# A change to a kernel

A Trainium2 kernel in raw Bass. Each change is traced through the code before it is run; then its result is given, and at the end why.

## The inputs

From the reference program:

~~~python
kernel_name = 'mk_macaron_d2_jaxref_r4_bed7a2'
~~~

The reference program's inputs, by name, type and shape:

~~~text
L0_attn_x: float32 [1, 4096, 256]
L0_attn_Wq: float32 [256, 256]
L0_attn_Wk: float32 [256, 256]
L0_attn_Wv: float32 [256, 256]
L0_attn_Wo: float32 [256, 256]
L0_attn_fmq_w: float32 [32, 32]
L0_attn_fmq_b: float32 [32]
L0_attn_fmk_w: float32 [32, 32]
L0_attn_fmk_b: float32 [32]
L0_attn_rms_w: float32 [32]
L0_ffn_router_w: float32 [8, 256]
L0_ffn_router_b: float32 [8]
L0_ffn_w_up: float32 [8, 512, 256]
L0_ffn_w_down: float32 [8, 256, 512]
L0_ffn_shared_w_up: float32 [1, 512, 256]
L0_ffn_shared_w_down: float32 [1, 256, 512]
L1_attn_Wqvk: float32 [256, 768]
L1_attn_Wo: float32 [256, 256]
L1_ffn_W_fc: float32 [1024, 256]
L1_ffn_W_proj: float32 [256, 1024]
~~~

## The kernel

This version passes the check below. Parts that the changes do not touch are left out, as marked.

~~~python
from contextlib import ExitStack
import concourse.bass as bass
from concourse import mybir
P = 128
D = 256
DC = D // P
EPS = 1e-5
F32 = mybir.dt.float32
F32R = mybir.dt.float32r
BF16 = mybir.dt.bfloat16
U32 = mybir.dt.uint32
ALU = mybir.AluOpType
ACT = mybir.ActivationFunctionType
AX_X = mybir.AxisListType.X
class Scope:
    def __init__(self, nc, ctx, stage):
        self.nc, self.ctx, self.stage = nc, ctx, stage
# ... lines 18 to 23 left out
    def sb(self, name, shape, dt=F32):
        return self.ctx.enter_context(self.nc.sbuf_tensor(f"{self.stage}_{name}", shape, dt))
    def ps(self, name, shape, dt=F32):
        return self.ctx.enter_context(self.nc.psum_tensor(f"{self.stage}_{name}", shape, dt))
    def sem(self, name):
        self.sems.append(self.nc.alloc_semaphore(name=f"{self.stage}_{name}"))
        return self.sems[-1]
BLOCK = 512
BLOCKS = 23
CONSTANTS = ("ident", "cols", "iota")
# ... lines 34 to 82 left out
def stage_norm(nc, core, stage, x1, x2, weights):
    T, x = core["T"], core["x"]
    RING = 4
    G = T // RING
    with ExitStack() as ctx:
        s = Scope(nc, ctx, stage)
# ... lines 89 to 96 left out
        def _(sp):
            for n, (dst, src, _, _) in enumerate(weights):
                sp.dma_start(dst[:, :], src).then_inc(weights_in[n], 16)
# ... lines 100 to 106 left out
        def tiles(eng, step):
            for k in range(RING):
                step(0, k, "first")
# ... lines 110 to 136 left out
        def _(pe):
            def transposes(t, k):
                pe.wait_ge(xn_ready, t + 1)
                for c in range(DC):
                    mm = pe.transpose(tr[k][:, c, :], xn[:, k, c * P:(c + 1) * P], core["ident"][:, :])
# ... lines 142 to 150 left out
def stage_route(nc, core, stage, x1, x2, xn, route, router, weights, load=None):
    T, x = core["T"], core["x"]
    RING = 4
    G = T // RING
    E = router["E"]
    with ExitStack() as ctx:
        s = Scope(nc, ctx, stage)
# ... lines 158 to 175 left out
        before = s.sb("before", [P, P])
# ... lines 177 to 179 left out
        slot = s.sb("slot", [P, 2, T])
        many = s.sb("many", [P, E, E])
        fills, base = s.sb("fills", [P, E]), s.sb("base", [P, E])
        ends = [s.sb(f"ends{k}", [P, 2 * E]) for k in range(2)]
# ... lines 184 to 201 left out
        def _(sp):
# ... lines 203 to 207 left out
            for n, (dst, src, _, _) in enumerate(weights):
                sp.dma_start(dst[:, :], src).then_inc(weights_in[n], 16)
# ... lines 210 to 216 left out
        def _(pool):
            for k in range(2):
                pool.memset(run[k][:, 0:T, :], 0.0).then_inc(cleared, 1)
                pool.memset(ends[k][:, 0:E], 0.0).then_inc(cleared, 1)
# ... lines 221 to 229 left out
        def _(dve):
# ... lines 231 to 291 left out
            dve.tensor_reduce(ends[0][:, E:2 * E], many[:, :, :], AX_X, ALU.add).then_inc(sstep, 1)
            n += 2
            for k, shift in enumerate((1, 2, 4)):
                a, b = ends[k % 2], ends[(k + 1) % 2]
# ... lines 296 to 299 left out
            dve.tensor_scalar(base[:, :], ends[1][:, E - 1:2 * E - 1], float(BLOCK), None, ALU.mult).then_inc(sstep, 1)
            dve.tensor_tensor(passed[:, :, :], iota[:, 0:BLOCKS].unsqueeze(2).broadcast_to([P, BLOCKS, E]),
                              ends[1][:, E:2 * E].unsqueeze(1).broadcast_to([P, BLOCKS, E]), ALU.is_ge).then_inc(sstep, 1)
# ... lines 303 to 311 left out
            for k in range(2):
                dve.tensor_reduce(slot[:, k, :], pick[:, k, :, :], AX_X, ALU.add).then_inc(sstep, 1)
            dve.tensor_copy(route["expert"][:, :], expert[:, 1, :]).then_inc(sstep, 1)
            dve.wait_ge(sstep, n + 10)
            dve.tensor_copy(route["slot"][:, :, :], slot[:, :, :]).then_inc(sstep, 1)
# ... lines 317 to 334 left out
        def _(pe):
            def transposes(t):
                pe.wait_ge(xn_ready, t + 1)
                for c in range(DC):
                    mm = pe.transpose(tr[t % RING][:, c, :], xn[:, t, c * P:(c + 1) * P], core["ident"][:, :])
# ... lines 340 to 347 left out
            def turn(n):
                for j in range(RING):
                    mm = pe.matmul(lgp[:, n * RING + j, :], lgT[:, j * P:(j + 1) * P], core["ident"][0:E, 0:E], start=True, stop=True)
                mm.then_inc(turned, 1)
# ... lines 352 to 356 left out
            for t in range(T):
# ... lines 358 to 360 left out
                if t % RING == RING - 1:
                    logits(t // RING)
                    if t >= RING:
                        pe.wait_ge(lgT_done, t // RING)
                        turn(t // RING - 1)
            pe.wait_ge(lgT_done, G)
            turn(G - 1)
# ... lines 368 to 374 left out
def stage_experts(nc, core, stage, x1, x2, xn, route, first_up, first_dn, up_dram, dn_dram, NE, gather):
    T, x = core["T"], core["x"]
    F = up_dram.shape[2] // DC
    FT = F // P
    TT = BLOCK // P
    G = T // TT
    N = BLOCK
    slots_x, slots_y = route["slots_x"], route["slots_y"]
    with ExitStack() as ctx:
        s = Scope(nc, ctx, stage)
# ... lines 385 to 431 left out
        def _(pool):
            for t in range(T):
                for k in range(2):
                    at = bass.IndirectOffsetOnAxis(ap=route["slot"][:, k, t:t + 1], axis=0)
                    pool.indirect_dma_start(slots_x[:, :], at, xn[:, t, :], None).then_inc(scattered, 16)
# ... lines 437 to 451 left out
            for t in range(T if gather else 0):
                if t >= RING:
                    pool.wait_ge(added, t - RING + 1)
                for k in range(2):
                    at = bass.IndirectOffsetOnAxis(ap=route["slot"][:, k, t:t + 1], axis=0)
                    pool.indirect_dma_start(y_in[t % RING][:, k, :], None, slots_y[:, :], at).then_inc(y_got[t % RING], 16)
        @block.tensor
        def _(pe):
            def ups(n, parts, first):
                for f in range(FT):
                    if not first:
# ... lines 463 to 475 left out
            def downs(n, first):
                for f in range(FT - 1):
                    pe.wait_ge(h_split, n * FT + f + 1)
                    for u in range(2):
                        if f == 0 and not first:
# ... lines 481 to 489 left out
            def transposes(j, k):
# ... lines 491 to 493 left out
                for c in range(DC):
                    for t in range(TT):
                        mm = pe.transpose(tr[c][:, t * P:(t + 1) * P], xr[k][:, t, c * P:(c + 1) * P], core["ident"][:, :])
                mm.then_inc(tr_done, 1)
            for g in range(G):
                at = slice(g * N, (g + 1) * N)
                v1, v2 = ([v[:, c, at] for c in range(DC)] for v in (x1, x2))
# ... lines 501 to 514 left out
        def _(act):
            def silus(n, first):
                for f in range(FT):
                    act.wait_ge(hp_ready, n * FT + f + 1)
                    if not first:
# ... lines 520 to 572 left out
def stage_spikes(nc, core, stage, x1, x2, fc, pj, out_dram=None):
    T, x = core["T"], core["x"]
    STEPS, BETA, THRESHOLD = 5, 0.9, 1.0
    F = fc[0].shape[1] // DC
    FT = F // P
    HT = 4
    TT = 4
    G = T // TT
    N = TT * P
    L = 2 + 3 * (STEPS - 1)
    with ExitStack() as ctx:
        s = Scope(nc, ctx, stage)
# ... lines 585 to 604 left out
        def _(pe):
            with pe.Fori(0, G) as g:
                for half in range(FT // HT):
                    for f in range(HT):
# ... lines 609 to 611 left out
                        for w, v in ((fc1, x1), (fc1, x2), (fc2, x1)):
                            for c in range(DC):
                                at = c * F + (half * HT + f) * P
                                mm = pe.matmul(hp[f][:, :], w[:, at:at + P], v[:, c, bass.ts(g, N)],
# ... lines 616 to 618 left out
                    for f in range(HT):
# ... lines 620 to 622 left out
                        at = (half * HT + f) * D
                        for t in range(TT):
                            for k, (a, b) in enumerate(((h1, pj1), (h1, pj2), (h2, pj1))):
                                mm = pe.matmul(yp[:, t, 0:D], a[:, f, t * P:(t + 1) * P], b[:, at:at + D],
# ... lines 627 to 630 left out
        def _(act):
            act.sem_inc(act_done, HT)
            act.sem_inc(relu_done, 2)
            act.sem_inc(y_ready, 1)
# ... lines 635 to 666 left out
        def _(dve):
            dve.sem_inc(h_split, HT)
            dve.sem_inc(h_used, HT)
            dve.sem_inc(y_free, 1)
            def first(g):
# ... lines 672 to 687 left out
            chain = [first]
            for k in range(1, STEPS):
                chain += [decay(y if k == 1 else mem), reset(y if k == 1 else mem), count]
            chain.append(add_to_x)
            def neuron_steps(g, todo):
# ... lines 693 to 696 left out
                if L - 1 in todo:
                    dve.wait_ge(neuron, g * L + L)
                    dve.sem_inc(y_free, 1)
            with dve.Fori(0, G) as i:
                neuron_steps(i, range(L))
def wait_if(eng, sem, value):
    if not isinstance(value, int) or value > 0:
        eng.wait_ge(sem, value)
def stage_linear_attention(nc, core, stage, ins, slots_y, slot, share):
# ... lines 706 to 709 left out
    with ExitStack() as ctx:
        s = Scope(nc, ctx, stage)
        RING, PART, AHEAD = 8, 4, 6
# ... lines 713 to 744 left out
        names = ("xn_ready", "tr_done", "xT_done", "q_ready", "k_ready", "v_ready", "q_done", "k_done", "v_done",
                 "kt_ready", "kt_done", "a_ready", "masked", "o_ready", "o_done", "sq_done", "S_done", "ss_done",
# ... lines 747 to 758 left out
        def _(sp):
            for dst, src in ((w_nat[0], ins["lwq"]), (w_nat[1], ins["lwk"]), (wv, ins["lwv"]), (wo_raw, ins["lwo"])):
                sp.dma_start(dst[:, :, :], src.rearrange("p (c n) -> p c n", c=DC)).then_inc(w_in, 16)
            for dst, src in ((b_raw[0], ins["lbq"]), (b_raw[1], ins["lbk"]), (rms, ins["lrms"]), (keep, ins["keep_kq"])):
                sp.dma_start(dst[:, :], src).then_inc(w_in, 16)
# ... lines 764 to 770 left out
        def _(pool):
            pool.memset(half_neg[:, :], -0.5).then_inc(half_set, 1)
            pool.wait_ge(half_set, 1)
            def gather(t):
                if t >= RING:
                    pool.wait_ge(added, t - RING + 1)
                for k in range(2):
                    at = bass.IndirectOffsetOnAxis(ap=slot[:, k, t:t + 1], axis=0)
                    pool.indirect_dma_start(y_in[t % RING][:, k, :], None, slots_y[:, :], at).then_inc(y_got[t % RING], 16)
            def part_rstd(q):
                at = slice(q * PART, (q + 1) * PART)
                pool.wait_ge(var_done, q + 1)
                pool.tensor_tensor(ln["rstd"][:, at], var[:, at], half_neg[:, 0:PART], ALU.pow).then_inc(rstd_done, 1)
# ... lines 784 to 795 left out
        def _(pe):
            pe.wait_ge(w_in, 16 * 8)
            pe.wait_ge(fm_in, 16 * 2 * 4)
            for n, dst in enumerate((qp, kp)):
                for c in range(DC):
                    for j in range(DC):
                        mm = pe.matmul(dst[:, c * DC + j, :], w_nat[n][:, j, c * P:(c + 1) * P], blocks[n][:, :],
# ... lines 803 to 805 left out
            def x_transposes(t, k):
                pe.wait_ge(m["xn_ready"], t + 1)
                wait_if(pe, m["v_done"], t)
                for c in range(DC):
                    mm = pe.transpose(trp[:, c, :], xn[:, k, c * P:(c + 1) * P], core["ident"][:, :])
                mm.then_inc(m["tr_done"], 1)
            def qk(t, k):
                pe.wait_ge(m["xT_done"], t + 1)
                for n, (dst, read, ready) in enumerate(((qp, "q_done", "q_ready"), (kp, "k_done", "k_ready"))):
                    wait_if(pe, m[read], t)
                    wf = w_feat[n][:, :, :, :, :].rearrange("p c h s e -> p c (h s e)")
                    for f in range(NP):
                        for c in range(DC):
                            mm = pe.matmul(dst[:, f, :], wf[:, c, f * P:(f + 1) * P], xT[:, k, c, :],
# ... lines 820 to 825 left out
            def k_transposes(t, k):
                pe.wait_ge(m["k_done"], t + 1)
                pe.wait_ge(m["S_done"], t * 2 + 2)
                for f in range(NP):
                    mm = pe.transpose(ktp[:, f, :], kf[:, k, f, :], core["ident"][:, :])
                mm.then_inc(m["kt_ready"], 1)
            def inside(t, k):
# ... lines 833 to 835 left out
                for f in range(NP):
                    for odd in range(2):
                        r = slice(DF * odd, DF * odd + DF)
                        mm = pe.matmul(ap[odd][:, f, :], kf[r, k, f, :], qf[r, k, f, :], start=True, stop=True)
                        if f == NP - 1:
                            mm.then_inc(m["a_ready"], 1)
# ... lines 842 to 857 left out
            def o_transposes(t, k):
                pe.wait_ge(m["on_done"], t + 1)
                wait_if(pe, m["x_done"], t)
                for c in range(DC):
                    mm = pe.transpose(oTp[:, c, :], on[:, k, c * P:(c + 1) * P], core["ident"][:, :])
# ... lines 863 to 872 left out
            def step(t, k, has_next, _):
                if has_next:
                    x_transposes(t + 1, 1 - k)
                inside(t, k)
                if has_next:
                    qk(t + 1, 1 - k)
                first = isinstance(t, int) and t == 0
                if not first:
                    o_transposes(t - 1, 1 - k)
                if has_next:
                    values(t + 1, 1 - k)
                outputs(t, k)
                if not first:
                    project(t - 1)
                if has_next:
# ... lines 888 to 892 left out
        def _(act):
# ... lines 894 to 919 left out
            def step(t, k, has_next, _):
                if has_next:
                    front(t + 1, 1 - k)
                o_out(t, k)
                if has_next:
# ... lines 925 to 927 left out
        def _(dve):
# ... lines 929 to 931 left out
            dve.sem_inc(m["S_done"], 1)
# ... lines 933 to 944 left out
            def part_var(q):
                at = slice(q * PART, (q + 1) * PART)
                mean_sum, mean_diff, dev_sum, diff_sq = (tmp[:, n, at] for n in range(4))
                dve.wait_ge(raw_done, (q + 1) * PART)
                dve.tensor_tensor(mean_sum, raw[:, at, 1], raw[:, at, 4], ALU.add).then_inc(ln_step, 1)
                dve.tensor_tensor(mean_diff, raw[:, at, 1], raw[:, at, 4], ALU.subtract).then_inc(ln_step, 1)
                dve.tensor_tensor(dev_sum, raw[:, at, 2], raw[:, at, 5], ALU.add).then_inc(ln_step, 1)
                dve.wait_ge(ln_step, 6 * q + 3)
                dve.tensor_scalar(ln["mean"][:, at], mean_sum, 0.5, None, ALU.mult).then_inc(ln_step, 1)
# ... lines 954 to 957 left out
                dve.tensor_tensor(var[:, at], dev_sum, diff_sq, ALU.add).then_inc(var_done, 1)
# ... lines 959 to 975 left out
            def mask(t, k):
                wait_if(dve, m["o_ready"], t - 1)
                for half in range(2):
                    dve.wait_ge(m["a_ready"], t * 2 + half + 1)
# ... lines 980 to 1005 left out
            def step(t, k, has_next, has_two):
                first = isinstance(t, int) and t == 0
# ... lines 1008 to 1010 left out
                if not first:
                    oT_out(t - 1)
                if has_next:
                    v_out(t + 1, 1 - k)
                add_S(t)
                if not first:
# ... lines 1017 to 1025 left out
def stage_softmax_attention(nc, core, stage, ins):
# ... lines 1027 to 1029 left out
    qk_parts = nc.dram_tensor(f"{stage}_qk_parts", (2, 2, H * HD, Tok), F32, kind="Internal").ap()
    with ExitStack() as ctx:
        s = Scope(nc, ctx, stage)
        o_all = s.sb("o_all", [P, T, H, HD])
        with ExitStack() as mid:
            sv = Scope(nc, mid, f"{stage}v")
            v = sv.sb("v", [P, T, H, HD])
            softmax_project(nc, core, f"{stage}p", ins, qk_parts, v, H, HD)
            softmax_heads(nc, core, f"{stage}h", ins, qk_parts, v, o_all, H, HD)
        softmax_output(nc, core, f"{stage}o", ins, o_all, H, HD)
def softmax_project(nc, core, stage, ins, qk_parts, v, H, HD):
    T, x = core["T"], core["x"]
    TT = 4
    G = T // TT
    N = TT * P
    with ExitStack() as ctx:
        s = Scope(nc, ctx, stage)
# ... lines 1047 to 1059 left out
        def groups(eng, step):
            step(0, 0, "first")
# ... lines 1062 to 1066 left out
        def _(sp):
            sp.dma_start(w[:, :, :], ins["swqvk"].rearrange("p (c n) -> p c n", c=DC)).then_inc(w_in, 16)
            with sp.Fori(0, G) as g:
                for j in range(4):
                    sp.wait_ge(m["part2"], g * 4 + (j + 1))
                    dst = qk_parts[j // 2, :, (j % 2) * P:(j % 2 + 1) * P, bass.ts(g, N)]
                    sp.dma_start(dst.rearrange("a p n -> p a n"), parts[j][:, :, :].bitcast(F32)).then_inc(stored[j], 16)
# ... lines 1074 to 1076 left out
        def _(pe):
            pe.wait_ge(w_in, 16)
            def transposes(t, k):
                pe.wait_ge(m["xn_ready"], t + 1)
                wait_if(pe, m["xT_done"], t - 1)
                for c in range(DC):
                    mm = pe.transpose(trp[k][:, c, :], xn[:, k, c * P:(c + 1) * P], core["ident"][:, :])
# ... lines 1084 to 1119 left out
                    wait_if(act, stored[j], g * 16)
                    act.activation(parts[j][:, 0, :], qp[j][:, :], ACT.Copy).then_inc(m["part1"], 1)
                    if position != "last":
                        xT_out(g * TT + (TT + j), j % 2, 1 - k, j)
            groups(act, step)
        @block.vector
        def _(dve):
            dve_stats(dve, x, T, ln)
            def normalise(t, k):
                wait_if(dve, m["tr_done"], t - 1)
                dve_normalise(dve, xn[:, k, :], x, ln, t).then_inc(m["xn_ready"], 1)
            for t in range(TT):
                normalise(t, t % 2)
            def step(g, k, position):
                if position != "last":
                    normalise(g * TT + TT, 0)
                for j in range(4):
                    n = g * 4 + j
                    dve.wait_ge(m["part1"], n + 1)
                    dve.tensor_tensor(parts[j][:, 1, :], qp[j][:, :], parts[j][:, 0, :].bitcast(F32),
                                      ALU.subtract).then_inc(m["part2"], 1)
                    if position != "last" and j < TT - 1:
                        normalise(g * TT + (TT + j + 1), (j + 1) % 2)
                for j in range(TT):
                    t = g * TT + j
                    dve.wait_ge(m["v_ready"], t + 1)
                    dve.tensor_copy(v[:, t, :, :], vp[j % 2][:, :, :]).then_inc(m["v_done"], 1)
            groups(dve, step)
def heads_plan(G, TG, LAG, LEAD):
    steps = [(g, kt) for g in range(G) for kt in range(TG * (g + 1))]
    NS, N = len(steps), TG * P
    tiles = [(t, c) for t in range(TG * G) for c in range(t // TG + 1)]
    ends = {g: max(i for i, s in enumerate(steps) if s[0] == g) for g in range(G)}
    full = 65 + 2 * N / 0.96
    def columns(g, kt):
        return N - max(0, kt - TG * g) * P
    def width(t, c):
        return min(N, (t + 1) * P - c * N)
    def reduce_cost(t, c):
        return 65 + 2 * width(t, c) / 0.96 + (320 if t % TG == TG - 1 and c == t // TG else 0)
    order = [(0, *i) for i in tiles[LEAD:]] + [(1, *i) for i in tiles[:LEAD]]
    total = sum(reduce_cost(t, c) for _, t, c in order)
    work = [330 + 204 + 330 * columns(*s) / N for s in steps]
# ... lines 1163 to 1169 stand in the diff
            cols = columns(g, kt)
            pe = max(pe, exp_end[-2])
            while True:
                started = slot_end[-2] <= pe
                late = n < NS and done < due[i] - 2 * full or i == NS - 1 and n < NS
                if late:
                    pe = max(pe, slot_end[-2])
# ... lines 1177 to 1186 stand in the diff
                    rel, t, c = order[n]
                    at[i].append((rel, "max", t, c))
# ... lines 1189 to 1196 stand in the diff
                slot_end.append(dve + 60)
            pe += 100 + 230 * cols / N + (110 if kt >= TG * g else 0)
            for h in range(2):
                act = max(act, pe + 200) + 55 + 0.86 * cols
                exp_end.append(act + 60)
            j = (i - LAG) % NS
            if (period or i >= LAG) and j in ends.values():
                act += 400
                outs.append((act + 300, period - (i < LAG), steps[j][0]))
            pe = max(pe, exp_end[-2 * LAG - 1]) + 107 + 427 * min(1, columns(*steps[j]) / (N // 2))
    return steps, [i[1:] for items in at for i in items if i[0] == 1], at, ends
def softmax_heads(nc, core, stage, ins, qk_parts, v, o_all, H, HD):
    T = core["T"]
    Tok = T * P
    PAIRS = H // 2
    TG = 4
    G = T // TG
    N = TG * P
    M = HD + 1
    KA, KS = 3 * HD, 3 * HD + 2
# ... lines 1217 to 1223 stand in the diff
    load_at = {6 + 10 * piece: piece for piece in range(PIECES)}
    def spans(step):
        g, kt = steps[step]
        lo = max(0, kt - TG * g) * P
        return [(qh, max(lo - qh * HN, 0)) for qh in range(2) if lo < (qh + 1) * HN]
    evict = {i: g for g, i in enumerate(group_end)}
    def ends_group(item):
        return item[1] == "max" and item[2] % TG == TG - 1 and item[3] == item[2] // TG
    DONE = (-1, "out", G - 1, 0)
    def takes(item):
        return 1
    def here(items, has_prev, has_next):
        return [i for i in items if (has_next or i[0] <= 0) and (has_prev or i[0] >= 0)]
    def ring(has_prev, has_next):
        place, n = {}, 0
        for items in at:
            for item in here(items, has_prev, has_next):
                place[item] = n
                n += takes(item) + (PAD if item == DONE else 0)
        return place, n
    PAD = 0
    PAD = -ring(True, True)[1] % A_RING
    places = {(hp, hn): ring(hp, hn)[0] for hp in (False, True) for hn in (False, True)}
    NPRO = sum(takes((0, *i)) for i in first)
    NB0, NB = ring(False, True)[1], ring(True, True)[1]
    def ring_base(pair):
        return NPRO if isinstance(pair, int) and pair == 0 else NPRO + (NB0 - NB) + pair * NB
    def ring_slot(pair, off):
        return (NPRO + off) % A_RING if isinstance(pair, int) and pair == 0 else (NPRO + NB0 + off) % A_RING
    def first_places():
        n = 0
        for item in first:
            yield n, item
            n += takes((0, *item))
    with ExitStack() as ctx:
        s = Scope(nc, ctx, stage)
        qs = [s.sb(f"qs{k}", [P, Tok], F32R) for k in range(2)]
        ks = [s.sb(f"ks{k}", [P, Tok], F32R) for k in range(2)]
        vh = [s.sb(f"vh{k}", [P, T, 2, M]) for k in range(2)]
        p = [s.sb(f"p{k}", [P, 2, N]) for k in range(P_RING)]
# ... lines 1264 to 1270 stand in the diff
        zero = s.sb("zero", [P, 1])
        op_sb = [s.sb(f"op_sb{k}", [P, HN]) for k in range(2)]
        og = [s.sb(f"og{k}", [P, TG, 2, M]) for k in range(2)]
        rden = [s.sb(f"rden{k}", [P, TG, 2, 1]) for k in range(2)]
        st = [s.ps(f"st{k}", [P, N]) for k in range(ST_RING)]
# ... lines 1276 to 1282 stand in the diff
        m = {n: s.sem(n) for n in names}
        block = ctx.enter_context(nc.Block())
        LOAD = 16 * 10 * PIECES
        LAST = ring_base(PAIRS - 1) + ring(True, False)[1]
        def pairs(eng, body):
            body(0, 0, 0, False, True)
            body(1, 1, 0, True, True)
            with eng.Fori(0, PAIRS // 2 - 2) as i:
                body(i * 2 + 2, 0, i + 1, True, True)
                body(i * 2 + 3, 1, i + 1, True, True)
            body(PAIRS - 2, 0, PAIRS // 2 - 1, True, True)
            body(PAIRS - 1, 1, PAIRS // 2 - 1, True, False)
        def low(g, kt):
            return max(0, kt - TG * g) * P
        @block.sync
        def _(sp):
            for n, name in enumerate(("hide_kq2", "hide_qk2", "ident2")):
                sp.dma_start(mask_raw[:, n, :, :], ins[name]).then_inc(mask_in, 16)
            def load(pair, k, piece):
                cols = slice(piece * N, (piece + 1) * N)
                for h in range(2):
                    rows = bass.ds((pair * 2 + h) * HD, HD)
                    b = 64 * h
                    for n, part in enumerate((0, 0, 1)):
                        sp.dma_start(qs[k][b + n * HD:b + (n + 1) * HD, cols].bitcast(F32), qk_parts[0, part, rows, cols]).then_inc(qk_in[k], 16)
# ... lines 1308 to 1325 stand in the diff
                        sp.wait_ge(m["s_ready"], pair * (2 * NS) + 2 * i)
# ... lines 1327 to 1334 stand in the diff
        def _(pool):
            for k in range(2):
                for h in range(2):
                    b = 64 * h + 2 * HD
                    pool.memset(ks[k][b:b + 32, :].bitcast(F32), 1.0).then_inc(ones_set, 1)
                    pool.wait_ge(ones_set, 2 * k + h + 1)
                pool.memset(vh[k][:, :, :, HD:M], 1.0).then_inc(m["vh_ready"], 1)
                pool.wait_ge(m["vh_ready"], k + 1)
            pool.memset(zeros[:, :], 0.0).then_inc(const_done, 1)
            pool.memset(zero[:, :], 0.0).then_inc(zero_set, 1)
            pool.wait_ge(zero_set, 1)
            def take_v(pair, k):
                if not (isinstance(pair, int) and pair < 2):
                    pool.wait_ge(m["pv_done"], pair * NS - NS)
                pool.tensor_tensor(vh[k][:, :, :, 0:HD], v[:, :, bass.ds(pair * 2, 2), :],
                                   zero[:, :].unsqueeze(2).unsqueeze(3).broadcast_to([P, T, 2, HD]), ALU.add).then_inc(m["vh_ready"], 1)
            def maxima_parts(pair, g):
                n = pair * G + g
                k = g % 2
                pool.wait_ge(m["neg_done"], n + 1)
                wait_if(pool, m_in, n * 32 - 32)
                pool.tensor_tensor(neg_parts[k][:, :, 0, :], neg[k][:, :, :],
                                   zero[:, :].unsqueeze(2).broadcast_to([P, 2, TG]), ALU.add).then_inc(m["part1_done"], 1)
                pool.wait_ge(m["part1_done"], n + 1)
                pool.tensor_tensor(neg_parts[k][:, :, 1, :], neg[k][:, :, :], neg_parts[k][:, :, 0, :].bitcast(F32),
                                   ALU.subtract).then_inc(m["parts_done"], 1)
            def normalise(pair, g, place):
                n = pair * G + g
                k = g % 2
                pool.wait_ge(m["a_free"], place + 1 + A_RING)
                pool.wait_ge(m["rden_done"], n + 1)
                pool.tensor_tensor(o_all[:, g * TG:(g + 1) * TG, bass.ds(pair * 2, 2), :], og[k][:, :, :, 0:HD],
                                   rden[k][:, :, :, :].broadcast_to([P, TG, 2, HD]), ALU.mult).then_inc(m["norm_done"], 1)
            pool.sem_inc(m["parts_done"], 2)
            pool.sem_inc(m["norm_done"], 2)
            take_v(0, 0)
            for n, item in first_places():
                if ends_group((0, *item)):
                    maxima_parts(0, item[1] // TG)
            def body(pair, k, half, has_prev, has_next):
                for i, items in enumerate(at):
                    for item in here(items, has_prev, has_next):
                        rel, kind, a, b = item
                        if ends_group(item):
                            maxima_parts(pair + rel, b)
                        if kind == "out":
                            normalise(pair + rel, a, ring_base(pair) + places[has_prev, has_next][item])
                    if has_next and i == group_end[3]:
                        take_v(pair + 1, 1 - k)
            pairs(pool, body)
            normalise(PAIRS - 1, G - 1, LAST)
        @block.tensor
        def _(pe):
            def product_a(pair, k, t, c, slot, h):
                width = min(N, (t + 1) * P - c * N)
                b = 64 * h
                return pe.matmul(ap[slot][:, h, 0:width], qs[k][b:b + KA, t * P:(t + 1) * P],
                                 ks[k][b:b + KA, c * N:c * N + width], start=True, stop=c != t // TG)
            def mask_a(t, c, slot):
                width = (t + 1) * P - c * N
                for half in range(2):
                    for h in range(2):
                        b = 64 * h
                        mm = pe.matmul(ap[slot][:, h, width - P:width], ident[b:b + 64, half, :],
                                       hide_qk[b:b + 64, half, :], start=False, stop=(half == 1))
                return mm
            def pass_a(pair, k, t, c, place, slot):
                pe.wait_ge(m["a_free"], place + 1)
                for h in range(2):
                    mm = product_a(pair, k, t, c, slot, h)
# ... lines 1405 to 1415 stand in the diff
                for j in range(2):
                    mm = pe.transpose(ap[slot][:, 0, j * P:(j + 1) * P], op_sb[g % 2][:, j * P:(j + 1) * P], core["ident"][:, :])
                mm.then_inc(m["a_ready"], count)
            def item_of(pair, k, item, place, slot):
# ... lines 1420 to 1427 stand in the diff
                g, kt = steps[i]
                lo = low(g, kt)
                diagonal = kt >= TG * g
                bank = [st[(2 * i + h) % ST_RING] for h in range(2)]
                if beside:
                    (rel, _, t, c), place, slot = beside
                    ka = (1 - k) if rel else k
                if kt == 0:
                    pe.wait_ge(m_in, pair * (32 * G) + 32 * (g + 1))
                for h in range(2):
                    b = 64 * h
                    pe.wait_ge(m["exp_done"], pair * (2 * NS) + 2 * i + 1 + h)
                    mm = pe.matmul(bank[h][:, lo:N], ks[k][b:b + KS, kt * P:(kt + 1) * P],
                                   qs[k][b:b + KS, g * N + lo:(g + 1) * N], start=True, stop=not diagonal)
                    if not diagonal:
                        mm.then_inc(m["s_ready"], 1)
                    if beside:
                        if h == 0:
                            pe.wait_ge(m["a_free"], place + 1)
                        mm_a = product_a(pair + rel, ka, t, c, slot, 1 - h)
                if diagonal:
                    for half in range(2):
                        for h in range(2):
                            b = 64 * h
                            mm = pe.matmul(bank[h][:, lo:lo + P], ident[b:b + 64, half, :], hide_kq[b:b + 64, half, :],
                                           start=False, stop=(half == 1))
                            if half == 1:
                                mm.then_inc(m["s_ready"], 1)
                if beside:
                    if c == t // TG:
                        mm_a = mask_a(t, c, slot)
                    mm_a.then_inc(m["a_ready"], 1)
            def values(pair, k, i):
                g, kt = steps[i]
                n = pair * G + g
                if i == 0:
                    pe.wait_ge(m["vh_ready"], pair + 3)
                if kt == 0:
                    wait_if(pe, m["op_out"], n)
                pe.wait_ge(m["exp_done"], pair * (2 * NS) + 2 * i + 5)
                for qh, lo in spans(i):
                    for h in range(2):
                        strip = 32 * (2 * h + qh)
                        mm = pe.matmul(op[strip:strip + M, lo:HN], vh[k][:, kt, h, :],
# ... lines 1472 to 1477 left out
            for n, item in first_places():
                item_of(0, 0, (0, *item), n, n % A_RING)
            def body(pair, k, half, has_prev, has_next):
                entered = False
                for i in range(NS):
                    items = here(at[i], has_prev, has_next)
                    if not entered and any(item[0] > 0 for item in items):
                        entered = True
                        pe.wait_ge(qk_in[1 - k], (half + 1 + k) * LOAD)
                    placed = [(item, ring_base(pair) + places[has_prev, has_next][item],
                               ring_slot(pair, places[has_prev, has_next][item])) for item in items]
                    paired = placed[:1] if items and items[0][1] == "max" else []
                    scores(pair, k, i, paired[0] if paired else None)
                    for item, place, slot in placed[len(paired):]:
                        item_of(pair, k, item, place, slot)
                    j = i - LAG
                    if j >= 0:
                        values(pair, k, j)
                    elif has_prev:
                        values(pair - 1, 1 - k, NS + j)
            pairs(pe, body)
            for j in range(NS - LAG, NS):
                values(PAIRS - 1, 1, j)
            gather(PAIRS - 1, G - 1, LAST, LAST % A_RING, 1)
        @block.scalar
        def _(act):
            act.wait_ge(mask_in, 48)
            for n, dst in enumerate((hide_kq, hide_qk, ident)):
                act.activation(dst[:, :, :], mask_raw[:, n, :, :], ACT.Copy).then_inc(const_done, 1)
            act.sem_inc(m["exp_done"], 3)
            act.wait_ge(m["op_zeroed"], 1)
            def exps(pair, k, i):
                g, kt = steps[i]
                lo = low(g, kt)
                act.wait_ge(m["s_ready"], pair * (2 * NS) + 2 * i + 1)
                wait_if(act, m["pv_done"], pair * NS + i + 1 - P_RING)
                for h in range(2):
                    if h:
                        act.wait_ge(m["s_ready"], pair * (2 * NS) + 2 * i + 2)
                    act.activation(p[i % P_RING][:, h, lo:N], st[(2 * i + h) % ST_RING][:, lo:N], ACT.Exp,
                                   scale=SCALE).then_inc(m["exp_done"], 1)
            def op_copy(pair, i, base, out):
                g = evict[i]
                act.wait_ge(m["pv_done"], pair * NS + i + 1)
                if g >= 2:
                    wait_if(act, m["a_ready"], base + out[0, "out", g - 2, 0] + 1)
                elif not (isinstance(pair, int) and pair == 0):
                    act.wait_ge(m["a_ready"], prev_out(pair, g))
                act.activation(op_sb[g % 2][:, :], op[:, :], ACT.Copy).then_inc(m["op_out"], 1)
            def prev_out(pair, g):
                if g == 1:
                    return ring_base(pair) + places[True, True][DONE] + 1
                first_pair = isinstance(pair, int) and pair == 1
                return ring_base(pair - 1) + places[not first_pair, True][0, "out", G - 2, 0] + 1
            def body(pair, k, half, has_prev, has_next):
                for i in range(NS):
                    exps(pair, k, i)
                    j = i - LAG
                    if j in evict:
                        op_copy(pair, j, ring_base(pair), places[has_prev, has_next])
                    elif has_prev and NS + j in evict:
                        first_pair = isinstance(pair, int) and pair == 1
                        op_copy(pair - 1, NS + j, ring_base(pair - 1), places[not first_pair, True])
            pairs(act, body)
            for j in range(NS - LAG, NS):
                if j in evict:
                    op_copy(PAIRS - 1, j, ring_base(PAIRS - 1), places[True, False])
        @block.vector
        def _(dve):
            dve.sem_inc(m["a_free"], A_RING)
            def reduce(pair, t, c, place, slot):
                width = min(N, (t + 1) * P - c * N)
                g = t // TG
                dve.wait_ge(m["a_ready"], place + 1)
                dve.reduce_max(top[g % 2][:, :, t % TG, c:c + 1], ap[slot][:, :, 0:width], AX_X).then_inc(m["a_free"], 1)
                if t % TG == TG - 1 and c == g:
                    dve.wait_ge(m["a_free"], place + 1 + A_RING)
# ... lines 1555 to 1564 stand in the diff
                def by_tile(tile):
                    return tile[:, :, :, :].rearrange("p (q j) h e -> p j h q e", j=2)
                dve.wait_ge(m["a_ready"], place + 1)
                dve.wait_ge(m["norm_done"], n + 1)
                dve.reciprocal(by_tile(rden[g % 2]), src[:, :, :, :, HD:M]).then_inc(m["rden_done"], 1)
                dve.tensor_copy(by_tile(og[g % 2]), src[:, :, :, :, 0:M]).then_inc(m["a_free"], count)
            def item_of(pair, item, place, slot):
# ... lines 1572 to 1579 stand in the diff
                item_of(0, (0, *item), n, n % A_RING)
            def body(pair, k, half, has_prev, has_next):
                for items in at:
                    for item in here(items, has_prev, has_next):
                        off = places[has_prev, has_next][item]
                        item_of(pair, item, ring_base(pair) + off, ring_slot(pair, off))
            pairs(dve, body)
            take_out(PAIRS - 1, G - 1, LAST, LAST % A_RING, 1)
def softmax_output(nc, core, stage, ins, o_all, H, HD):
    T, x = core["T"], core["x"]
    with ExitStack() as ctx:
        s = Scope(nc, ctx, stage)
        wo = s.sb("wo", [P, DC, D])
        oT = s.sb("oT", [P, 4, DC, P])
        trp = [s.ps(f"trp{k}", [P, DC, P]) for k in range(4)]
        yp = [s.ps(f"yp{k}", [P, D]) for k in range(4)]
        w_in = s.sem("w_in")
        m = {n: s.sem(n) for n in ("tr_done", "oT_done", "y_ready", "x_done")}
        block = ctx.enter_context(nc.Block())
        @block.sync
        def _(sp):
            sp.dma_start(wo[:, :, :], ins["swo"].rearrange("p (c n) -> p c n", c=DC)).then_inc(w_in, 16)
        @block.tensor
        def _(pe):
            def transposes(t):
                wait_if(pe, m["oT_done"], t - 3)
                for c in range(DC):
                    o = o_all[:, t, c * (H // 2):(c + 1) * (H // 2), :].rearrange("p h e -> p (h e)")
                    mm = pe.transpose(trp[t % 4][:, c, :], o, core["ident"][:, :])
                mm.then_inc(m["tr_done"], 1)
            transposes(0)
            transposes(1)
            pe.wait_ge(w_in, 16)
            for t in range(T):
                if t + 2 < T:
                    transposes(t + 2)
                pe.wait_ge(m["oT_done"], t + 1)
                wait_if(pe, m["x_done"], t - 3)
                for c in range(DC):
                    mm = pe.matmul(yp[t % 4][:, :], oT[:, t % 4, c, :], wo[:, c, :], start=(c == 0), stop=(c == DC - 1))
                mm.then_inc(m["y_ready"], 1)
        @block.scalar
        def _(act):
            for t in range(T):
# ... lines 1624 to 1632 left out
def build(nc, ins, out_dram):
    Tok = ins["x"].shape[0]
    T = Tok // P
    with ExitStack() as ctx:
        s = Scope(nc, ctx, "core")
        NE = ins["up"].shape[0]
        core = dict(T=T, x=s.sb("x", [P, T, D]), ident=s.sb("ident", [P, P]), cols=s.sb("cols", [P, 4]),
                    iota=s.sb("iota", [P, 32]))
        slot, share = s.sb("slot", [P, 2, T], U32), s.sb("share", [P, 2, T])
        slots_x, slots_y = (nc.dram_tensor(n, (BLOCKS * BLOCK, D), F32, kind="Internal").ap() for n in ("slots_x", "slots_y"))
        for n, kind in enumerate(STAGES):
            if kind in ("moe", "spike"):
                with ExitStack() as parts:
                    sp = Scope(nc, parts, f"{kind}{n}")
                    x1 = sp.sb("xT1", [P, DC, Tok], F32R)
                    x2 = sp.sb("xT2", [P, DC, Tok], F32R)
                    first, second = (ins["up"][NE - 1], ins["dn"][NE - 1]) if kind == "moe" else (ins["fc"], ins["proj"])
                    weights = []
                    for j, src in enumerate((first, second)):
                        shape = list(src.shape)
                        weights.append((sp.sb(f"raw{j}", shape), src, sp.sb(f"first{j}", shape, F32R),
                                        sp.sb(f"second{j}", shape, F32R)))
                    if kind == "moe":
                        xn = sp.sb("xn", [P, T, D])
                        route = dict(slot=slot, share=share,
# ... lines 1658 to 1666 left out
            if kind == "lin":
                stage_linear_attention(nc, core, f"lin{n}", ins, slots_y, slot, share)
            if kind == "soft":
                stage_softmax_attention(nc, core, f"soft{n}", ins)
def kernel(**inputs):
# ... lines 1672 to 1692 left out
    arrays = {
# ... lines 1694 to 1698 left out
        "ident": np.eye(P, dtype=np.float32),
# ... lines 1700 to 1723 left out
    for name, v in arrays.items():
        ins[name] = nc.dram_tensor(f"in_{name}", v.shape, mybir.dt.from_np(v.dtype), kind="ExternalInput").ap()
    out = nc.dram_tensor("out_0", (x.shape[0] * x.shape[1], D), F32, kind="ExternalOutput").ap()
# ... lines 1727 to 1729 left out
~~~

## The check

Each version is built for the chip and then run in the instruction-level simulator with its race detector on. The run must end, and the outputs must be finite and agree with the reference within bounds. A version can fail by a data race, a semaphore race, a deadlock, NaN or inf, wrong values, a read of memory that it has not written, or a refusal by the build. The simulator fills memory that was never written with NaN and refuses most reads of bytes that still belong to an earlier tile.

## Change 1, to the kernel above

~~~diff
--- before.py
+++ after.py
@@ -1163,7 +1163,7 @@
     due = [sum(work[:i + 1]) / sum(work) * total for i in range(NS)]
     pe = act = dve = 0
     exp_end, slot_end, seen = [0] * 4, [0, 0], [0] * NS
-    turns, outs, values_end = [], [], {}
+    outs = []
     for period in range(4):
         at, done, n = [[] for _ in steps], 0, 0
         for i, (g, kt) in enumerate(steps):
@@ -1177,10 +1177,7 @@
                     started = True
                 if not started:
                     break
-                if turns and turns[0][0] <= pe and not late:
-                    at[i].append((turns[0][1] - period, "turn", turns.pop(0)[2], 0))
-                    pe, cost = pe + 150, 300
-                elif outs and outs[0][0] <= pe and not late:
+                if outs and outs[0][0] <= pe and not late:
                     at[i].append((outs[0][1] - period, "out", outs.pop(0)[2], 0))
                     pe, cost = pe + 350, 480
                 elif n < NS and done < due[i] + full:
@@ -1189,8 +1186,6 @@
                     cost = reduce_cost(t, c)
                     pe += 100 + 220 * width(t, c) / N + (110 if c == t // TG else 0)
                     n, done = n + 1, done + cost
-                    if cost > full:
-                        turns.append((max(dve, pe + 200) + cost + 1000, period + rel, t // TG))
                 else:
                     break
                 dve = max(dve, pe + 200) + cost
@@ -1217,7 +1212,7 @@
     SCALE = float(D) ** -0.5
     P_RING, ST_RING, A_RING, LAG = 4, 3, 2, 2
     HN = N // 2
-    steps, first, at, ends = heads_plan(G, TG, LAG, 10 * TG)
+    steps, first, at, ends = heads_plan(G, TG, LAG, 11 * TG)
     NS = len(steps)
     group_end = [ends[g] for g in range(G)]
     PIECES = G
@@ -1264,7 +1259,7 @@
         top = [s.sb(f"top{k}", [P, 2, TG, G]) for k in range(2)]
         neg = [s.sb(f"neg{k}", [P, 2, TG]) for k in range(2)]
         neg_parts = [s.sb(f"neg_parts{k}", [P, 2, 2, TG], F32R) for k in range(2)]
-        neg_rows = [s.sb(f"neg_rows{k}", [4 * TG, P], F32R) for k in range(2)]
+        neg_rows = nc.dram_tensor(f"{stage}_neg_rows", (2, 4 * TG, P), F32, kind="Internal").ap()
         mask_raw = s.sb("mask_raw", [P, 3, 2, P])
         hide_kq, hide_qk, ident = (s.sb(n, [P, 2, P], BF16) for n in ("hide_kq", "hide_qk", "identb"))
         zeros = s.sb("zeros", [P, N], BF16)
@@ -1276,7 +1271,7 @@
         ap = [s.ps(f"ap{k}", [P, 2, N]) for k in range(A_RING)]
         op = s.ps("op", [P, HN])
         mask_in, const_done, ones_set, m_in = (s.sem(n) for n in ("mask_in", "const_done", "ones_set", "m_in"))
-        zero_set = s.sem("zero_set")
+        zero_set, rows_in = s.sem("zero_set"), s.sem("rows_in")
         qk_in = [s.sem(f"qk_in{k}") for k in range(2)]
         names = ("a_ready", "a_free", "neg_done", "part1_done", "parts_done", "s_ready", "exp_done",
                  "pv_done", "op_out", "vh_ready", "rden_done", "norm_done", "op_zeroed")
@@ -1308,18 +1303,23 @@
                     src = qk_parts[1, 0:2, rows, cols]
                     sp.dma_start(ks[k][b:b + 2 * HD, cols].bitcast(F32), src).then_inc(qk_in[k], 16)
                     sp.dma_start(ks[k][b + 2 * HD:b + 3 * HD, cols].bitcast(F32), qk_parts[1, 0, rows, cols]).then_inc(qk_in[k], 16)
-            def maxima(pair, k, g, place):
-                sp.wait_ge(m["a_free"], place + 1 + A_RING)
+            def maxima(pair, k, g):
+                n = pair * G + g
+                wait_if(sp, m_in, n * 32 - 32)
+                sp.wait_ge(m["parts_done"], n + 3)
+                sp.dma_start(neg_rows[g % 2].rearrange("r p -> p r"),
+                             neg_parts[g % 2][:, :, :, :].rearrange("p h a t -> p (h a t)").bitcast(F32)).then_inc(rows_in, 16)
+                sp.wait_ge(rows_in, pair * (16 * G) + 16 * (g + 1))
                 for h in range(2):
                     dst = qs[k][64 * h + KA:64 * h + KS, g * N:(g + 1) * N]
-                    sp.dma_start(dst.bitcast(F32).rearrange("a (t p) -> a t p", p=P),
-                                 neg_rows[g % 2][2 * TG * h:2 * TG * (h + 1), :].bitcast(F32)).then_inc(m_in, 16)
+                    sp.dma_start(dst.bitcast(F32), neg_rows[g % 2, 2 * TG * h:2 * TG * (h + 1), :]
+                                 .rearrange("(a t) p -> a (t p)", a=2)).then_inc(m_in, 16)
             sp.wait_ge(ones_set, 4)
             for piece in range(PIECES):
                 load(0, 0, piece)
             for n, item in first_places():
-                if item[0] == "turn":
-                    maxima(0, 0, item[1], n)
+                if ends_group((0, *item)):
+                    maxima(0, 0, item[1] // TG)
             def body(pair, k, half, has_prev, has_next):
                 for i, items in enumerate(at):
                     if has_next and i in load_at:
@@ -1327,8 +1327,8 @@
                         load(pair + 1, 1 - k, load_at[i])
                     for item in here(items, has_prev, has_next):
                         rel, kind, a, b = item
-                        if kind == "turn":
-                            maxima(pair + rel, (1 - k) if rel else k, a, ring_base(pair) + places[has_prev, has_next][item])
+                        if ends_group(item):
+                            maxima(pair + rel, (1 - k) if rel else k, b)
             pairs(sp, body)
             sp.wait_ge(m_in, 32 * G * PAIRS)
         @block.gpsimd
@@ -1405,11 +1405,6 @@
                 if c == t // TG:
                     mm = mask_a(t, c, slot)
                 mm.then_inc(m["a_ready"], 1)
-            def turn(pair, g, place, slot):
-                pe.wait_ge(m["a_free"], place + 1)
-                pe.wait_ge(m["parts_done"], pair * G + g + 3)
-                pe.transpose(ap[slot][0:4 * TG, 0, 0:P], neg_parts[g % 2][:, :, :, :].rearrange("p h a t -> p (h a t)").bitcast(F32),
-                             core["ident"][:, :]).then_inc(m["a_ready"], 1)
             def gather(pair, g, place, slot, count):
                 pe.wait_ge(m["a_free"], place + 1)
                 pe.wait_ge(m["op_out"], pair * G + g + 1)
@@ -1420,8 +1415,6 @@
                 rel, kind, a, b = item
                 if kind == "max":
                     pass_a(pair + rel, (1 - k) if rel else k, a, b, place, slot)
-                elif kind == "turn":
-                    turn(pair + rel, a, place, slot)
                 else:
                     gather(pair + rel, a, place, slot, 1 + (PAD if item == DONE else 0))
             def scores(pair, k, i, beside):
@@ -1555,10 +1548,6 @@
                     dve.wait_ge(m["parts_done"], pair * G + g + 1)
                     dve.tensor_reduce(neg[g % 2][:, :, :], top[g % 2][:, :, :, 0:g + 1], AX_X, ALU.max,
                                       negate=True).then_inc(m["neg_done"], 1)
-            def rows_out(pair, g, place, slot):
-                dve.wait_ge(m["a_ready"], place + 1)
-                wait_if(dve, m_in, pair * (32 * G) + 32 * g)
-                dve.tensor_copy(neg_rows[g % 2][:, :], ap[slot][0:4 * TG, 0, 0:P]).then_inc(m["a_free"], 1)
             def take_out(pair, g, place, slot, count):
                 n = pair * G + g
                 src = ap[slot][:, 0, 0:2 * P].rearrange("p (j h q e) -> p j h q e", j=2, h=2, q=2)
@@ -1572,8 +1561,6 @@
                 rel, kind, a, b = item
                 if kind == "max":
                     reduce(pair + rel, a, b, place, slot)
-                elif kind == "turn":
-                    rows_out(pair + rel, a, place, slot)
                 else:
                     take_out(pair + rel, a, place, slot, 1 + (PAD if item == DONE else 0))
             for n, item in first_places():
~~~

### Trace

1. Inventory, in diff order.
- `heads_plan`: `turns` and the "turn" items go, so `at` holds only "max" and "out".
- LEAD goes from `10 * TG` to `11 * TG` (40 to 44 tiles).
- `neg_rows` moves from two SBUF tiles [16, 128] to an Internal DRAM tensor (2, 16, 128), F32.
- Semaphore `rows_in` is new.
- SP `maxima` loses its `a_free` wait. It gains waits on `m_in` and `parts_done`, a DMA to `neg_rows`, a wait on `rows_in`, and a new source pattern for the two DMAs into `qs`. It is now called at `ends_group` items.
- PE loses `turn`.
- DVE loses `rows_out`, and with it `wait_if(dve, m_in, pair * (32 * G) + 32 * g)`.

2. Shapes. `neg_parts[g % 2]` flattened "p (h a t)" is [128, 16], and `neg_rows[g % 2].rearrange("r p -> p r")` is [128, 16] with last step 128. Each element is a 4-byte run, so about 2048 runs, 128 per engine: far below 65,535. The source is bitcast to F32 and the DRAM tensor is F32, so nothing casts on SP. For h = 1, rows 8 to 15 become "a (t p)" = [2, 512], and `qs[k][64 * h + KA:64 * h + KS, g * N:(g + 1) * N]` is [2, 512] since KS - KA = 2. Row order h, a, t matches the row order of the old transpose. The partition stays in dim 0 on the SBUF side. The layout is right.

3. Does the DRAM round trip have its read after write? `.then_inc(rows_in, 16)` is followed by `sp.wait_ge(rows_in, pair * (16 * G) + 16 * (g + 1))`. With n = pair*G + g, that is 16(n+1), all increments issued so far. For n = 0 it is 16, for n = 1 it is 32. Only one rows DMA is ever open, so this wait has a single meaning. Closed by that line.

4. Does SP read finished `neg_parts`? `parts_done` starts at 2 and gains 1 per group, so n + 3 is reached when group n's second part is written. The Pool overwrites slot k for group n after `wait_if(pool, m_in, n * 32 - 32)`. Groups up to n-2 can give at most 32(n-1). A mixed count would include group n-1's dst DMAs, issued after `rows_in` was met for n-1 and so also for n-2. Either way the rows DMA of n-2 has finished reading. No fault on `neg_parts`.

5. The plan. The printed constants (BLOCKS 23, `group_end[3]`, LEAD of ten tile-rows) suggest G = 8 and 144 tiles. Then `first` has 44 tiles: groups 0 to 3, plus (16,0) to (16,3). Tile (16,4) comes with rel 0. The partial group 4 writes `top[0]` after group 2's reduction on DVE, and DVE sees every c of 0..4 before group 4's own reduction. Group 7's scores start at step 112 and need 100 tiles of rel 0. Pacing gives roughly 112, so its end item falls earlier than the wait. Group 5 needs 40 by step 60, and group 6 needs 68 by step 84. rel 1 begins near step 100, past the last load at step 76.

6. Could SP's new blocking wait close a cycle? `maxima(n)` waits on Pool, which waits on `neg_done`, which DVE gives after PE's pass of the same item. PE waits on `m_in` only at kt == 0 of a group whose end item is earlier. `load` waits on scores of earlier steps. Pool's wait for 32(n-1) needs SP's group n-2, earlier in SP's order. No cycle appears.

7. Ring counts. `takes` remains 1 for every item, and PE, DVE, `places` and NPRO all drop the turn items together. PAD again makes NB even, and the DONE item still adds `1 + PAD` on both sides. NPRO = 44 places the first body item at slot 0, and DVE computes the same. Consistent.

8. Now `m_in`. Each group adds 32 from two DMAs. Before the change, the DMAs of group n read rows written by `rows_out`, which first waited for m_in ≥ 32n. So every earlier dst DMA had landed before group n's could be issued. That wait is gone. Is there a substitute? SP waits `wait_if(sp, m_in, n * 32 - 32)`, one group less. The `rows_in` count comes only from the rows DMAs.

9. By hand, pair 0:
- n = 0: no wait on `m_in`. Rows DMA, waited, then dst DMAs A0 and A1 (16 each).
- n = 1: value 0, so `wait_if` skips. After `parts_done` ≥ 4, rows DMA, `rows_in` ≥ 32, then dst DMAs B0 and B1. Nothing has waited on `m_in` for A0 or A1.
- n = 2: SP waits m_in ≥ 32. The increments of four DMAs, worth 64, may be open. A0 + B0 meets it, and so do partial counts of all four. The next rows DMA writes `neg_rows[0]`.

The Trainium skill's DMA page says that DMAs sharing one semaphore in flight can fill each other's counts, and that completion is not FIFO per issuing engine. The same SP queue therefore does not order A1's count on `m_in` before B0's.

10. Does another path order A before B? Pool `maxima_parts(1)` has m_in value 0, hence no wait. DVE's group 1 reduction waits on `parts_done`, not on `m_in`. PE during the prologue waits only on `a_free` and operand semaphores, with its first `m_in` wait at `scores` of step 0. So no printed line orders their counts on `m_in`.

11. The PE side: at pair 0, g = 0, `pe.wait_ge(m_in, 32)` precedes the read of `qs[0]` rows KA:KS, columns 0:512. Group 1's DMAs can supply part of the 32. A middle trip, n = 20: SP issues after ≥ 608, while group 19 may be open, and PE's wait for 640 can be filled by group 20. At the end, `sp.wait_ge(m_in, 32 * G * PAIRS)` is the total and unambiguous.

12. Weight. Real timing would probably separate groups by several microseconds of reductions plus the rows round trip, so values would likely come out right. The ambiguity itself is present on every schedule, since no wait on `m_in` stands between A and B. Its first meeting is the m_in ≥ 32 wait in the prologue (SP or Pool). The likely report is a semaphore race on `m_in`; a detector that takes same-queue DMAs as ordered would let the version pass.

Verdict before the run: it fails with a semaphore race (chance of passing: 30 in 100).

### Result

The version was refused by the build.

~~~text
ValueError: Your last dimension for soft4h_neg_rows ap.ap=[[1, 128], [128, 16]] isn't contiguous! This results in O(n) DMAs for 1 element each. Fix or silence with `dma_start(..., allow_slow_non_contiguous=True)` or `with nc.allow_non_contiguous_dma(reason=...)`, which add [1, 1] padding
  line 1038, in stage_softmax_attention: softmax_heads(nc, core, f"{stage}h", ins, qk_parts, v, o_all, H, HD)
  line 1292, in softmax_heads: @block.sync
  line 1322, in _: maxima(0, 0, item[1] // TG)
  line 1310, in maxima: sp.dma_start(neg_rows[g % 2].rearrange("r p -> p r"),
~~~

## Trying a fix

The message prints [[1, 128], [128, 16]] for the destination `neg_rows[g % 2].rearrange("r p -> p r")`: 128 partitions at step 1, then a last dimension of 16 elements at step 128, hence one-element runs. Step 2 counted those runs only against the descriptor limit. The change set this off by using the DRAM store as the transpose. A [P, 16] DRAM layout would only move step 16 into the load. A repair must transpose before the store. The Trainium skill's DMA page gives VectorE a 32×32 SBUF transpose, so DVE turns `neg` padded to 32 columns, Pool splits the result, and four stores write 32-element runs. The trip through DRAM and the shorter ring stay. The open `m_in` count of steps 8 to 11 is closed by waiting for 32n.

~~~diff
--- before.py
+++ after.py
@@ -1258,7 +1258,8 @@
         p = [s.sb(f"p{k}", [P, 2, N]) for k in range(P_RING)]
         top = [s.sb(f"top{k}", [P, 2, TG, G]) for k in range(2)]
-        neg = [s.sb(f"neg{k}", [P, 2, TG]) for k in range(2)]
-        neg_parts = [s.sb(f"neg_parts{k}", [P, 2, 2, TG], F32R) for k in range(2)]
-        neg_rows = nc.dram_tensor(f"{stage}_neg_rows", (2, 4 * TG, P), F32, kind="Internal").ap()
+        neg = [s.sb(f"neg{k}", [P, 8, TG]) for k in range(2)]
+        neg_t = [s.sb(f"neg_t{k}", [P, 8, TG]) for k in range(2)]
+        neg_parts = [s.sb(f"neg_parts{k}", [P, 2, 8, TG], F32R) for k in range(2)]
+        neg_rows = nc.dram_tensor(f"{stage}_neg_rows", (2, 2, 2 * TG, P), F32, kind="Internal").ap()
         mask_raw = s.sb("mask_raw", [P, 3, 2, P])
         hide_kq, hide_qk, ident = (s.sb(n, [P, 2, P], BF16) for n in ("hide_kq", "hide_qk", "identb"))
@@ -1272,5 +1273,5 @@
         op = s.ps("op", [P, HN])
         mask_in, const_done, ones_set, m_in = (s.sem(n) for n in ("mask_in", "const_done", "ones_set", "m_in"))
-        zero_set, rows_in = s.sem("zero_set"), s.sem("rows_in")
+        zero_set, rows_in, neg_max = s.sem("zero_set"), s.sem("rows_in"), s.sem("neg_max")
         qk_in = [s.sem(f"qk_in{k}") for k in range(2)]
         names = ("a_ready", "a_free", "neg_done", "part1_done", "parts_done", "s_ready", "exp_done",
@@ -1306,13 +1307,15 @@
             def maxima(pair, k, g):
                 n = pair * G + g
-                wait_if(sp, m_in, n * 32 - 32)
+                wait_if(sp, m_in, n * 32)
                 sp.wait_ge(m["parts_done"], n + 3)
-                sp.dma_start(neg_rows[g % 2].rearrange("r p -> p r"),
-                             neg_parts[g % 2][:, :, :, :].rearrange("p h a t -> p (h a t)").bitcast(F32)).then_inc(rows_in, 16)
-                sp.wait_ge(rows_in, pair * (16 * G) + 16 * (g + 1))
+                for q in range(4):
+                    src = neg_parts[g % 2][32 * q:32 * q + 2 * TG, :, :, :].rearrange("p a j t -> p a (j t)")
+                    sp.dma_start(neg_rows[g % 2, :, :, 32 * q:32 * q + 32].rearrange("a r p -> r a p"),
+                                 src.bitcast(F32)).then_inc(rows_in, 16)
+                sp.wait_ge(rows_in, pair * (64 * G) + 64 * (g + 1))
                 for h in range(2):
                     dst = qs[k][64 * h + KA:64 * h + KS, g * N:(g + 1) * N]
-                    sp.dma_start(dst.bitcast(F32), neg_rows[g % 2, 2 * TG * h:2 * TG * (h + 1), :]
-                                 .rearrange("(a t) p -> a (t p)", a=2)).then_inc(m_in, 16)
+                    sp.dma_start(dst.bitcast(F32), neg_rows[g % 2, :, TG * h:TG * (h + 1), :]
+                                 .rearrange("a t p -> a (t p)")).then_inc(m_in, 16)
             sp.wait_ge(ones_set, 4)
             for piece in range(PIECES):
@@ -1344,4 +1347,7 @@
             pool.memset(zero[:, :], 0.0).then_inc(zero_set, 1)
             pool.wait_ge(zero_set, 1)
+            for k in range(2):
+                pool.memset(neg[k][:, :, :], 0.0).then_inc(zero_set, 1)
+            pool.wait_ge(zero_set, 3)
             def take_v(pair, k):
                 if not (isinstance(pair, int) and pair < 2):
@@ -1354,8 +1360,8 @@
                 pool.wait_ge(m["neg_done"], n + 1)
                 wait_if(pool, m_in, n * 32 - 32)
-                pool.tensor_tensor(neg_parts[k][:, :, 0, :], neg[k][:, :, :],
-                                   zero[:, :].unsqueeze(2).broadcast_to([P, 2, TG]), ALU.add).then_inc(m["part1_done"], 1)
+                pool.tensor_tensor(neg_parts[k][:, 0, :, :], neg_t[k][:, :, :],
+                                   zero[:, :].unsqueeze(2).broadcast_to([P, 8, TG]), ALU.add).then_inc(m["part1_done"], 1)
                 pool.wait_ge(m["part1_done"], n + 1)
-                pool.tensor_tensor(neg_parts[k][:, :, 1, :], neg[k][:, :, :], neg_parts[k][:, :, 0, :].bitcast(F32),
+                pool.tensor_tensor(neg_parts[k][:, 1, :, :], neg_t[k][:, :, :], neg_parts[k][:, 0, :, :].bitcast(F32),
                                    ALU.subtract).then_inc(m["parts_done"], 1)
             def normalise(pair, g, place):
@@ -1547,6 +1553,9 @@
                     dve.wait_ge(m["a_free"], place + 1 + A_RING)
                     dve.wait_ge(m["parts_done"], pair * G + g + 1)
-                    dve.tensor_reduce(neg[g % 2][:, :, :], top[g % 2][:, :, :, 0:g + 1], AX_X, ALU.max,
-                                      negate=True).then_inc(m["neg_done"], 1)
+                    dve.tensor_reduce(neg[g % 2][:, 0:2, :], top[g % 2][:, :, :, 0:g + 1], AX_X, ALU.max,
+                                      negate=True).then_inc(neg_max, 1)
+                    dve.wait_ge(neg_max, pair * G + g + 1)
+                    dve.transpose(neg_t[g % 2][:, :, :].rearrange("p j t -> p (j t)"),
+                                  neg[g % 2][:, :, :].rearrange("p j t -> p (j t)")).then_inc(m["neg_done"], 1)
             def take_out(pair, g, place, slot, count):
                 n = pair * G + g
~~~

Every DRAM access now ends in unit step: 32 elements stored, 512 loaded. Four stores give 64 per group, matching `rows_in`. The SP wait for 32n leaves one group open on `m_in`. Pool's memsets precede its `parts_done` increment, which DVE awaits, and `parts_done` also protects `neg_t`. The tiles take less SBUF than the removed `neg_rows` pair did. The main risks are the VectorE `transpose` call, whose signature no printed line shows, and an ordering or pacing fault that the build refusal hid. Chance of passing: 62 in 100.

The patched version passed the check.

The pass confirms that 32-column blocks turned by `dve.transpose` give contiguous stores and right values; it was not run on a chip. The fault is cured. Given up is the overlap of group n's store with group n-1's loads, and DVE gains a transpose. No run tested the `m_in` wait alone. "A repair must transpose before the store" was too strong: the message also names `allow_slow_non_contiguous=True` and `nc.allow_non_contiguous_dma`, which keep the slow store. "The tiles take less SBUF" is off: `neg`, `neg_t` and `neg_parts` total 1024 bytes per partition, equal to the removed pair; 832 are new.

## Why change 1 failed

The deciding rule comes from the build's message: in a raw Bass kernel like this one, a DMA whose last dimension is strided is refused unless the call or its context allows it. The Trainium skill's DMA page gives the cost behind it: a strided last dimension lowers to one descriptor per element. Before the change PE transposed the parts, and the DMAs copied rows of P contiguous elements out of SBUF, so no DMA had to turn anything.

On a chip. The build refuses this version, so no program exists and nothing reaches a chip.

The trace in hindsight. Step 2 left out the deciding test. Its counts and its row order hold. It wrote down the pattern, tested the 65,535 limit, dtype, partition and row order, and ended "The layout is right". That the builder accepts a strided last dimension was assumed. The printed code gave a warning: other DMAs that rearrange, such as `dst.rearrange("a p n -> p a n")`, keep a last dimension of step 1.

Steps 8 to 11 hold as a reading of the waits on `m_in`: for n = 1, `n * 32 - 32` is 0, so groups 0 and 1 can both have increments open on `m_in`. The failing version never ran, so no run shows this as a fault. The patched version waits for `n * 32` and does not have that overlap. Step 12 ranked this first although a refusal precedes any run.

Step 5's G = 8 is an inference.

To carry over. When a change adds a DMA on a rearranged DRAM tensor, write out its [step, count] pairs and check that the last step is 1 before studying semaphores. If the last dimension is strided, the build of a raw Bass kernel refuses the DMA unless the call or its context allows the slow pattern. To avoid the one-element runs here, the data has to be transposed elsewhere, since a [P, 16] DRAM layout only moves the stride to the load.
